# A change to a kernel

A Trainium2 kernel in Tile for eight cores. Each change is traced through the code before it is run; then its result is given, and at the end why.

## The inputs

From the reference program:

~~~python
kernel_name = 'mk_seq_postln_d1_jaxref_r8_c81600'
~~~

The reference program's inputs, by name, type and shape, before any split over the cores:

~~~text
L0_attn_x: bfloat16 [32, 256, 128]
L0_attn_Wq: bfloat16 [512, 128]
L0_attn_Wk: bfloat16 [512, 128]
L0_attn_Wv: bfloat16 [1024, 128]
L0_ffn_w1_w: bfloat16 [512, 128]
L0_ffn_w1_s: bfloat16 [512]
L0_ffn_w2_w: bfloat16 [512, 128]
L0_ffn_w2_s: bfloat16 [512]
L0_ffn_h1_w: bfloat16 [512, 512]
L0_ffn_h1_s: bfloat16 [512]
L0_ffn_h2_w: bfloat16 [512, 512]
L0_ffn_h2_s: bfloat16 [512]
L0_ffn_w3_w: bfloat16 [128, 512]
L0_ffn_w3_s: bfloat16 [128]
~~~

## The kernel

This version passes the check below.

~~~python
from concourse import bass, mybir
from concourse.libnrt import (
    PhysicalAddress,
    get_dma_mask_from_physical,
    logical_to_physical_core_id,
)
from concourse.masks import make_identity
AF = mybir.ActivationFunctionType
GELU = AF.Gelu_apprx_tanh
ALU = mybir.AluOpType
BF = mybir.dt.bfloat16
F32 = mybir.dt.float32
ET = mybir.EngineType
B, H, EPS = 4, 8, 1e-5
GROUPS = ((0, 1, 2), (3, 4, 5), (6, 7))
BANK = 2048
WARM = 24
ORDER = """
QK_0_0_2/v/0 QK_0_1_3/s/1 QK_0_1_1/v/2 QK_0_1_2/s/3 V_1_0_0/v/4 QK_0_0_3/s/5 V_1_1_0/v/6 V_0_0_1/s/7 V_2_1_1/s/0
QK_0_1_0/s/1 QK_0_0_1/v/2 FW_1/-/ QK_0_0_0/v/3 S_1_3/-/6 S_1_2/-/4 V_1_1_1/v/0 V_1_0_1/v/2 FW_0/-/ V_0_1_0/v/1
QK_1_0_1/v/3 V_0_0_0/s/0 S_1_1/-/6 S_1_0/-/4 FW3/-/ V_0_1_1/v/2 PP_1_2/-/0 QK_1_0_0/s/3 PP_1_1/-/6 S_0_2/-/4 S_0_1/-/0
PP_1_0/-/2 QK_1_0_3/s/6 S_0_3/-/4 QK_1_1_1/s/7 PS_1_1/-/ QK_1_1_0/s/0 PS_1_0/-/ V_2_0_0/v/1 QK_1_1_2/v/6 PP_0_1/-/2
QK_1_0_2/s/1 S_0_0/-/4 PS_1_2/-/ PP_0_2/-/6 PS_1_3/-/ QK_1_1_3/s/0 V_2_1_0/v/1 S_2_0/-/2 PS_0_1/-/ LNA_1/-/ S_2_1/-/4
PP_0_0/-/6 PS_0_0/-/ V_2_0_1/s/0 SC/-/ S_2_3/-/2 LNB_1/v/ PS_0_2/-/ V_3_1_0/s/1 V_3_0_0/v/4 PP_2_0/-/6 PS_0_3/-/
X1T_1/s/0 S_2_2/-/2 PP_2_2/-/4 L0_1_1/-/1,0 S_3_0/-/6 S_3_1/-/2 S_3_2/-/4 LNA_0/-/ V_3_0_1/s/1 PP_2_1/-/6 V_3_1_1/s/0
PP_3_0/-/2 L0_1_0/-/4,5 LNB_0/p/ PS_2_0/-/ S_3_3/-/6 PS_2_1/-/ PP_3_1/-/0 PS_2_2/-/ X1T_0/s/2 PS_2_3/-/ HS_3_0/-/3
L0_0_0/-/4,2 L0_0_1/-/6,5 H1_1_0/-/7 HS_3_1/-/ LNA_2/-/ H1_1_1/-/4 PP_3_2/-/0 FLAG/-/ H1_0_1/-/2 H1_0_0/-/6 LNB_2/v/
FLAGPE/-/7 HS_3_2/-/ FLAGV/-/ LNA_3/-/ LNB_3/-/ X1T_2/v/2 IF/-/ CC/-/ H2_0_0/-/4 H2_0_1/-/6 X1T_3/s/7 L0_2_0/-/0,1
L0_2_1/-/2,3 H2_1_1/-/5 L3_0/-/4 L0_3_1/-/6,0 L0_3_0/-/7,5 H2_1_0/-/1 H1_2_0/-/2 H1_2_1/-/6 L3_1/-/3 LNC_0/-/
H1_3_1/-/2 H2_2_0/-/1 H2_2_1/-/0 LND_0/-/ LNC_1/-/ H1_3_0/-/7 L3_2/-/6 H2J_0_1/-/5 H2J_0_0/-/7 LND_1/-/ GA_0/-/
LNC_2/-/ H2J_1_1/-/6 LND_2/-/ H2J_1_0/-/4 L3J_0/-/5 L3J_1/-/2 GA_1/-/ LNCJ_0/-/ LNCJ_1/-/ LNDJ_0/-/ GA_2/-/ LNDJ_1/-/
GA_3/-/
"""
HEADSUM = (4, 4, 4, 0)
def input_shard_spec():
    return {"L0_attn_x": (("core_a", "core_b", "hbm"), None, None)}
def kernel(tc, ins, outs):
    nc = tc.nc
    out = outs[0]
    x = ins["L0_attn_x"]
    with (
        tc.sbuf_pool(name="const", bufs=1) as cp,
        tc.sbuf_pool(name="work", bufs=2) as wp,
        tc.sbuf_pool(name="pt", bufs=14) as pp,
        tc.psum_pool(name="psum", bufs=1) as ps,
    ):
        uid = [0]
        def bank(b, shape, dt=F32):
            uid[0] += 1
            return ps.tile(shape, dt, name=f"ps{uid[0]}", tag=f"ps{uid[0]}", offset=b * BANK)
        xT = cp.tile([128, B, 256], BF, name="xT")
        xn = cp.tile([128, B, 2, 128], BF, name="xn")
        wqn = cp.tile([128, 4, 128], BF, name="wqn")
        wkn = cp.tile([128, 4, 128], BF, name="wkn")
        wqT = cp.tile([128, 512], BF, name="wqT")
        wkT = cp.tile([128, 512], BF, name="wkT")
        wvT = cp.tile([128, 8, 128], BF, name="wvT")
        wr = [cp.tile([128, 512], BF, name="w1r"), cp.tile([128, 512], BF, name="w2r")]
        hr = [cp.tile([128, 4, 512], BF, name="h1r"), cp.tile([128, 4, 512], BF, name="h2r")]
        w3r = cp.tile([128, 4, 128], BF, name="w3r")
        w1T = cp.tile([128, 512], BF, name="w1T")
        w2T = cp.tile([128, 512], BF, name="w2T")
        w3T = cp.tile([128, 4, 128], BF, name="w3T")
        srow = [cp.tile([128, n], BF, name=f"srow{i}") for i, n in enumerate((512, 512, 128))]
        scol = cp.tile([128, 2, 4], BF, name="scol")
        hs = cp.tile([128, 2, 4], F32, name="hs")
        def dmaT(o, i):
            nc.sync.dma_start(out=o, in_=i, transpose=True)
        def dma_srow(eng, i):
            sn = ins[f"L0_ffn_{('w1', 'w2', 'w3')[i]}_s"]
            eng.dma_start(out=srow[i][:], in_=sn.rearrange("(a o) -> a o", a=1).to_broadcast([128, sn.shape[0]]))
        zero = cp.tile([128, 128], BF, name="zero")
        nc.vector.memset(zero[:], 0.0)
        nc.sync.dma_start(out=wqn[:], in_=ins["L0_attn_Wq"].rearrange("(p c) d -> p c d", c=4))
        nc.scalar.dma_start(out=wkn[:], in_=ins["L0_attn_Wk"].rearrange("(p c) d -> p c d", c=4))
        warm = cp.tile([128, 1], F32, name="warm")
        nc.vector.memset(warm[:], 0.0)
        nc.scalar.activation(out=warm[:], in_=warm[:], func=AF.Exp)
        dmaT(xT[:, 0:2].rearrange("d b n -> d (b n)"), x[0:2].rearrange("b n d -> (b n) d"))
        dma_srow(nc.scalar, 0)
        dmaT(wvT[:].rearrange("i c d -> i (c d)"), ins["L0_attn_Wv"][:, :])
        dma_srow(nc.scalar, 1)
        dmaT(xT[:, 2:4].rearrange("d b n -> d (b n)"), x[2:4].rearrange("b n d -> (b n) d"))
        nc.scalar.dma_start(out=xn[:, 0:3], in_=x[0:3].rearrange("b (p j) d -> p b j d", p=128))
        dmaT(wr[0][:], ins["L0_ffn_w1_w"][:, :])
        dmaT(wr[1][:], ins["L0_ffn_w2_w"][:, :])
        dmaT(w3r[:], ins["L0_ffn_w3_w"][:, :])
        dma_srow(nc.sync, 2)
        dmaT(hr[0][:], ins["L0_ffn_h1_w"][:, :])
        dmaT(hr[1][:], ins["L0_ffn_h2_w"][:, :])
        for i in range(2):
            nc.sync.dma_start(out=scol[:, i], in_=ins[f"L0_ffn_h{i + 1}_s"].rearrange("(c p) -> p c", p=128))
        for r in range(2):
            nc.sync.dma_start(out=xn[64 * r : 64 * r + 64, 3], in_=x[3].rearrange("(j q r) d -> r q j d", j=2, r=2)[r])
        ident = cp.tile([128, 128], BF, name="ident")
        make_identity(nc, ident[:])
        kc = cp.tile([128, 4, 2], F32, name="kc")
        nc.gpsimd.memset(kc[:, :, 0:1], EPS)
        nc.gpsimd.memset(kc[:, :, 1:2], -0.5)
        ones = cp.tile([128, 1], BF, name="ones")
        nc.gpsimd.memset(ones[:], 1.0)
        V = cp.tile([128, B, 2, 8, 129], BF, name="V")
        nc.gpsimd.memset(V[:, :, :, :, 128:129].rearrange("p b m h o -> p (b m h) o"), 1.0)
        g = nc.gpsimd
        def fold_w(i):
            g.tensor_tensor(out=(w1T, w2T)[i][:], in0=wr[i][:], in1=srow[i][:], op=ALU.mult)
        def scales():
            g.tensor_scalar(out=hs[:, 0], in0=scol[:, 0], scalar1=0.5, scalar2=None, op0=ALU.mult)
            g.tensor_scalar(out=hs[:, 1], in0=scol[:, 1], scalar1=1.0, scalar2=None, op0=ALU.mult)
        def fold_w3():
            g.tensor_tensor(out=w3T[:], in0=w3r[:], in1=srow[2][:].unsqueeze(1).to_broadcast([128, 4, 128]), op=ALU.mult)
        def evac(o, i, eng):
            if eng == "v":
                nc.vector.tensor_copy(out=o, in_=i)
            else:
                nc.scalar.copy(out=o, in_=i)
        QT = cp.tile([128, 4, B, 256], BF, name="QT")
        KT = cp.tile([128, 4, B, 256], BF, name="KT")
        x1 = cp.tile([128, B, 2, 128], BF, name="x1")
        x1T = cp.tile([128, B, 2, 128], BF, name="x1T")
        recv = [cp.tile([128, 8, n, 2, 128], BF, name=f"recv{n}") for n in (2, 1)]
        yj = cp.tile([128, 2, 128], BF, name="yj")
        recv += [cp.tile([64, 7, 2, 128], BF, name=f"recvj{j}") for j in range(2)]
        R = cp.tile([128, B, 2, 8, 1], F32, name="R")
        def fl(t):
            return t.rearrange("p b j d -> p (b j) d")
        def fl2(t):
            return t.rearrange("p b j d -> p (b j d)")
        def xq(b):
            if b < 3:
                return xT[:, b, :].rearrange("d (p j) -> d j p", j=2)
            return xT[:, b, :].rearrange("d (j q r) -> d j r q", j=2, r=2)
        def xk(half):
            return xT[:, 2 * half : 2 * half + 2, :].rearrange("d b n -> d (b n)")
        def qk1(w, half, c, eng, bk):
            wT, dst = ((wqT, QT), (wkT, KT))[w]
            t = bank(bk, [128, 512])
            lhsT = wT[:, 128 * c : 128 * c + 128]
            if w == 1:
                nc.tensor.matmul(t[:], lhsT=lhsT, rhs=xk(half), start=True, stop=True)
            else:
                for i in range(2):
                    nc.tensor.matmul(t[:, 256 * i : 256 * i + 256], lhsT=lhsT, rhs=xq(2 * half + i), start=True, stop=True)
            evac(dst[:, c, 2 * half : 2 * half + 2].rearrange("p b n -> p (b n)"), t[:], eng)
        def v1(b, mb, k, eng, bk):
            t = bank(bk, [128, 4, 128])
            nc.tensor.matmul(t[:].rearrange("p c d -> p (c d)"), lhsT=xT[:, b, 128 * mb : 128 * mb + 128],
                             rhs=wvT[:, 4 * k : 4 * k + 4].rearrange("p c d -> p (c d)"), start=True, stop=True)
            evac(V[:, b, mb, 4 * k : 4 * k + 4, 0:128], t[:], eng)
        def ln_stats(srcs, eps_dve=False, sqrt_act=False):
            n = len(srcs)
            st = wp.tile([128, 4, 6], F32, tag="st", name="st", bufs=8)
            mv = wp.tile([128, 4, 2], F32, tag="mv", name="mv", bufs=8)
            rs = wp.tile([128, 4, 1], F32, tag="rs", name="rs", bufs=8)
            for j in range(n):
                nc.vector.bn_stats(out=st[:, j, :], in_=srcs[j])
            for j in range(n):
                nc.vector.bn_aggr(out=mv[:, j, :], in_=st[:, j, :])
            if sqrt_act:
                nc.scalar.activation(out=rs[:, 0:n], in_=mv[:, 0:n, 1:2], func=AF.Sqrt, bias=kc[:, 0, 0:1])
                nc.vector.reciprocal(out=rs[:, 0:n], in_=rs[:, 0:n])
                return mv, rs
            if eps_dve:
                nc.vector.tensor_scalar(out=rs[:, 0:n], in0=mv[:, 0:n, 1:2], scalar1=EPS, scalar2=None, op0=ALU.add)
            else:
                nc.gpsimd.tensor_tensor(out=rs[:, 0:n], in0=mv[:, 0:n, 1:2], in1=kc[:, 0:n, 0:1], op=ALU.add)
            nc.gpsimd.tensor_tensor(out=rs[:, 0:n], in0=rs[:, 0:n], in1=kc[:, 0:n, 1:2], op=ALU.pow)
            return mv, rs
        def ln_apply(srcs, dsts, mv, rs, e=nc.vector):
            for j in range(len(srcs)):
                e.tensor_scalar(out=dsts[j], in0=srcs[j], scalar1=mv[:, j, 0:1], scalar2=rs[:, j],
                                        op0=ALU.subtract, op1=ALU.mult)
        pts, zs, accs, lns = {}, {}, {}, {}
        def scores(b, c, bk):
            t = bank(bk, [128, 2, 2, 256])
            for mb in range(2):
                for hh in range(2):
                    sl = slice(64 * hh, 64 * hh + 64)
                    nc.tensor.matmul(t[:, hh, mb, :], lhsT=KT[sl, c, b, 128 * mb : 128 * mb + 128],
                                     rhs=QT[sl, c, b, :], start=True, stop=True)
            pt = pp.tile([128, 2, 2, 256], BF, tag="pt", name="pt")
            nc.scalar.activation(out=pt[:], in_=t[:], func=AF.Exp)
            pts[b, c] = pt
        def pv(b, gi, bk):
            g = GROUPS[gi]
            n = len(g)
            if b not in zs:
                zs[b] = wp.tile([128, 2, 8, 128], BF, tag="z", name="z", bufs=4)
            t = bank(bk, [128, 2, 512])
            for nb in range(2):
                for s, h in enumerate(g):
                    for mb in range(2):
                        nc.tensor.matmul(t[:, nb, 129 * s : 129 * s + 129],
                                         lhsT=pts[b, h // 2][:, h % 2, mb, 128 * nb : 128 * nb + 128],
                                         rhs=V[:, b, mb, h, :], start=(mb == 0), stop=(mb == 1))
            o = t[:, :, 0 : 129 * n].rearrange("p b (s d) -> p b s d", d=129)
            r = R[:, b, :, g[0] : g[0] + n]
            nc.vector.reciprocal(out=r, in_=o[:, :, :, 128:129])
            nc.vector.tensor_tensor(out=zs[b][:, :, g[0] : g[0] + n, :], in0=o[:, :, :, 0:128],
                                    in1=r.to_broadcast([128, 2, n, 128]), op=ALU.mult)
        zps = {}
        def poolsum(b, i):
            z, g = zs[b], nc.gpsimd
            if HEADSUM[b] == 1:
                if b not in zps:
                    zps[b] = wp.tile([128, 2, 4, 128], BF, tag="zp", name="zp")
                g.tensor_tensor(out=zps[b][:, :, 2 * i : 2 * i + 2], in0=z[:, :, 4 * i : 4 * i + 2], in1=z[:, :, 4 * i + 2 : 4 * i + 4], op=ALU.add)
                return
            if b not in zps:
                zps[b] = wp.tile([128, 2, 4, 128], F32, tag="zq", name="zq", bufs=4)
            q = zps[b]
            if i < 2:
                g.tensor_tensor(out=q[:, :, 2 * i : 2 * i + 2], in0=z[:, :, 4 * i : 4 * i + 2], in1=z[:, :, 4 * i + 2 : 4 * i + 4], op=ALU.add)
            elif i == 2:
                g.tensor_tensor(out=q[:, :, 0:2], in0=q[:, :, 0:2], in1=q[:, :, 2:4], op=ALU.add)
            else:
                a = wp.tile([128, 2, 128], F32, tag="acc", name="acc", bufs=4)
                g.tensor_tensor(out=a[:], in0=q[:, :, 0, :], in1=q[:, :, 1, :], op=ALU.add)
                g.tensor_tensor(out=a[:], in0=a[:], in1=xn[:, b], op=ALU.add)
                accs[b] = a
        def headsum(b, gi, bk=None):
            if gi == 0:
                accs[b] = bank(bk, [128, 2, 128])
                nc.tensor.matmul(accs[b][:], lhsT=ident[:], rhs=xn[:, b], start=True, stop=False)
            if HEADSUM[b] == 1:
                parts, end = [zps[b][:, :, k, :] for k in (2 * gi, 2 * gi + 1)], gi == 1
            else:
                parts, end = [zs[b][:, :, h, :] for h in GROUPS[gi]], gi == 2
            for k, z in enumerate(parts):
                nc.tensor.matmul(accs[b][:], lhsT=ident[:], rhs=z, start=False, stop=(end and k == len(parts) - 1))
        def acc(b):
            return [accs[b][:, j, :] for j in range(2)]
        def ln1_a(b):
            lns[b] = ln_stats(acc(b), eps_dve=True)
        def ln1_b(b, eng):
            ln_apply(acc(b), [x1[:, b, j, :] for j in range(2)], *lns[b], nc.gpsimd if eng == "p" else nc.vector)
        g0 = cp.tile([128, 4, B, 256], BF, name="g0")
        g1 = cp.tile([128, 4, B, 256], BF, name="g1")
        g2 = cp.tile([128, 4, B, 256], BF, name="g2")
        def x1t(b, eng, bk):
            t = bank(bk, [128, 2, 128], BF)
            for j in range(2):
                nc.tensor.transpose(t[:, j, :], x1[:, b, j, :], ident[:])
            evac(x1T[:, b], t[:], eng)
        def l0(b, c, banks):
            gate(x1T[:, b].rearrange("p j d -> p (j d)"), g0[:, 2 * c : 2 * c + 2, b, :], c, banks)
        def gate(rhs, dst, c, banks):
            ta = bank(banks[0], [128, 2, 256])
            tb = bank(banks[1], [128, 2, 256])
            for t, w in ((ta, w1T), (tb, w2T)):
                for k in range(2):
                    o = 128 * (2 * c + k)
                    nc.tensor.matmul(t[:, k, :], lhsT=w[:, o : o + 128], rhs=rhs, start=True, stop=True)
            th = wp.tile([128, 2, 256], F32, tag="th", name="th", bufs=4)
            nc.scalar.activation(out=th[:], in_=ta[:], func=AF.Tanh, scale=0.5)
            sl = wp.tile([128, 2, 256], F32, tag="sl", name="sl", bufs=4)
            nc.vector.scalar_tensor_tensor(out=sl[:], in0=th[:], scalar=1.0, in1=ta[:], op0=ALU.add, op1=ALU.mult)
            nc.vector.tensor_tensor(out=dst, in0=sl[:], in1=tb[:], op=ALU.mult)
        def hidden(src, dst, i, b, op, bk, lo=0, hi=256):
            t = bank(bk, [128, 2, hi - lo])
            for k in range(2):
                o = 128 * (2 * op + k)
                for ic in range(4):
                    nc.tensor.matmul(t[:, k, :], lhsT=hr[i][:, ic, o : o + 128], rhs=src[:, ic, b, lo:hi],
                                     start=(ic == 0), stop=(ic == 3))
            for k in range(2):
                nc.scalar.activation(out=dst[:, 2 * op + k, b, lo:hi], in_=t[:, k, :], func=GELU, scale=hs[:, i, 2 * op + k : 2 * op + k + 1])
        ln2 = {}
        def l3(blocks, bk):
            n = len(blocks)
            t = bank(bk, [128, n, 128])
            for i, (b, j) in enumerate(blocks):
                if n == 1:
                    nc.tensor.matmul(t[:, i, :], lhsT=ident[:], rhs=x1[:, b, j, :], start=True, stop=False)
                for ic in range(4):
                    nc.tensor.matmul(t[:, i, :], lhsT=g2[:, ic, b, 128 * j : 128 * j + 128],
                                     rhs=w3T[:, ic, :], start=(ic == 0 and n > 1), stop=(ic == 3))
            ln2[blocks[0]] = [t, blocks]
        def ln2_a(key):
            t, blocks = ln2[key]
            if len(blocks) > 1:
                r = wp.tile([128, 2, 128], F32, tag="r2", name="r2", bufs=4)
                nc.vector.tensor_tensor(out=r[:], in0=t[:], in1=x1[:, key[0]], op=ALU.add)
                t = r
            srcs = [t[:, i, :] for i in range(len(blocks))]
            last = key == (3, 1)
            if last:
                nc.scalar.activation(out=warm[:], in_=kc[:, 0, 0:1], func=AF.Sqrt)
            ln2[key] = [srcs, blocks, ln_stats(srcs, eps_dve=True, sqrt_act=last)]
        def ln2_b(key):
            srcs, blocks, mr = ln2[key]
            dsts = [yj[:, j, :] if b == 3 else recv[b // 2][:, 0, b % 2, j, :] for b, j in blocks]
            ln_apply(srcs, dsts, *mr)
        fi = cp.tile([1, 1], mybir.dt.int32, name="fi")
        f3 = cp.tile([128, 1], BF, name="f3")
        fps = []
        def flag_rows():
            Rf = R[:].rearrange("p a b c o -> p (a b c o)")
            f1 = wp.tile([128, 64], F32, tag="f1", name="f1")
            f2 = wp.tile([128, 64], F32, tag="f2", name="f2")
            nc.vector.tensor_scalar(out=f1[:], in0=Rf, scalar1=1e-24, scalar2=None, op0=ALU.is_ge)
            nc.vector.scalar_tensor_tensor(out=f2[:], in0=Rf, scalar=1e24, in1=f1[:], op0=ALU.is_le, op1=ALU.mult)
            nc.vector.tensor_reduce(out=f3[:], in_=f2[:], axis=mybir.AxisListType.X, op=ALU.min)
        def flag_count(bk):
            fps.append(bank(bk, [1, 1]))
            nc.tensor.matmul(fps[0][:], lhsT=f3[:], rhs=ones[:], start=True, stop=True)
        def flag_value():
            nc.vector.tensor_scalar(out=fi[:], in0=fps[0][:], scalar1=127.5, scalar2=None, op0=ALU.is_lt)
        def exact_attention(b, c, z):
            qs = wp.tile([128, 256], BF, tag="qs", name="qs")
            ks = wp.tile([128, 256], BF, tag="ks", name="ks")
            nc.vector.tensor_copy(out=qs[:], in_=QT[:, bass.ds(c, 1), bass.ds(b, 1), :].rearrange("p c b n -> p (c b n)"))
            nc.vector.tensor_copy(out=ks[:], in_=KT[:, bass.ds(c, 1), bass.ds(b, 1), :].rearrange("p c b n -> p (c b n)"))
            for hh in range(2):
                sl, h = slice(64 * hh, 64 * hh + 64), bass.ds(2 * c + hh, 1)
                for nb in range(2):
                    t = bank(0, [128, 256])
                    nc.tensor.matmul(t[:], lhsT=qs[sl, 128 * nb : 128 * nb + 128], rhs=ks[sl, :], start=True, stop=True)
                    nm = wp.tile([128, 1], F32, tag="nm", name="nm")
                    nc.vector.tensor_reduce(out=nm[:], in_=t[:], axis=mybir.AxisListType.X, op=ALU.max)
                    nc.vector.tensor_scalar(out=nm[:], in0=nm[:], scalar1=-1.0, scalar2=None, op0=ALU.mult)
                    pn = wp.tile([128, 256], BF, tag="pn", name="pn")
                    nc.scalar.activation(out=pn[:], in_=t[:], func=AF.Exp, bias=nm[:, 0:1])
                    tt = bank(1, [128, 2, 128], BF)
                    for mb in range(2):
                        nc.tensor.transpose(tt[:, mb, :], pn[:, 128 * mb : 128 * mb + 128], ident[:])
                    pm = wp.tile([128, 2, 128], BF, tag="pm", name="pm")
                    nc.vector.tensor_copy(out=pm[:], in_=tt[:])
                    o = bank(2, [128, 129])
                    for mb in range(2):
                        nc.tensor.matmul(o[:], lhsT=pm[:, mb, :], rhs=V[:, bass.ds(b, 1), mb, h, :].rearrange("p b h d -> p (b h d)"),
                                         start=(mb == 0), stop=(mb == 1))
                    r = wp.tile([128, 1], F32, tag="rr", name="rr")
                    nc.vector.reciprocal(out=r[:], in_=o[:, 128:129])
                    nc.vector.tensor_scalar(out=z[:, nb, h, :].rearrange("p h d -> p (h d)"), in0=o[:, 0:128], scalar1=r[:, 0:1], scalar2=None, op0=ALU.mult)
        def exact_x1():
            with tc.For_i(0, B, 1) as b:
                z = wp.tile([128, 2, 8, 128], BF, tag="z", name="z", bufs=4)
                with tc.For_i(0, 4, 1) as c:
                    exact_attention(b, c, z)
                a = bank(3, [128, 2, 128])
                nc.tensor.matmul(a[:], lhsT=ident[:], rhs=xn[:, bass.ds(b, 1)].rearrange("p b j d -> p (b j) d"), start=True, stop=False)
                for h in range(H):
                    nc.tensor.matmul(a[:], lhsT=ident[:], rhs=z[:, :, h, :], start=False, stop=(h == H - 1))
                srcs = [a[:, j, :] for j in range(2)]
                xs = wp.tile([128, 2, 128], BF, tag="xs", name="xs")
                ln_apply(srcs, [xs[:, j, :] for j in range(2)], *ln_stats(srcs))
                nc.vector.tensor_copy(out=x1[:, bass.ds(b, 1)].rearrange("p b j d -> p (b j) d"), in_=xs[:])
                ffn_hidden(b, xs)
        def ffn_hidden(b, xs):
            t = bank(0, [128, 2, 128], BF)
            for j in range(2):
                nc.tensor.transpose(t[:, j, :], xs[:, j, :], ident[:])
            xt = wp.tile([128, 1, 2, 128], BF, tag="xt", name="xt")
            nc.vector.tensor_copy(out=xt[:, 0], in_=t[:])
            nc.scalar.copy(out=x1T[:, bass.ds(b, 1)], in_=xt[:])
            gs = [wp.tile([128, 4, 1, 256], BF, tag=f"gs{i}", name=f"gs{i}", bufs=1) for i in range(2)]
            for c in range(2):
                gate(xt[:, 0].rearrange("p j d -> p (j d)"), gs[0][:, 2 * c : 2 * c + 2, 0, :], c, (1, 2))
            for op in range(2):
                hidden(gs[0], gs[1], 0, 0, op, 3)
            nc.scalar.copy(out=g0[:, :, bass.ds(b, 1), :], in_=gs[0][:])
            nc.scalar.copy(out=g1[:, :, bass.ds(b, 1), :], in_=gs[1][:])
        outv = out.rearrange("(r b) (p j) d -> b p r (j d)", b=B, p=128)
        outj = out.rearrange("(r b) (j q t) d -> b j q r (t d)", b=B, j=2, t=2)
        slots = [recv[0][:, 1:8], recv[1][:, 1:8], recv[2][:], recv[3][:]]
        def chunk_sends(i, slot):
            if i < 2:
                return [(recv[i][:, slot + 1].rearrange("p b j d -> p (b j d)"), recv[i][:, 0].rearrange("p b j d -> p (b j d)"))]
            return [(recv[i][:, slot, r], yj[64 * r : 64 * r + 64, i - 2, :]) for r in range(2)]
        def chunk_store(i):
            if i < 2:
                for b in range(2 - i):
                    nc.sync.dma_start(out=outv[2 * i + b], in_=recv[i][:, :, b].rearrange("p s j d -> p s (j d)"))
            else:
                nc.sync.dma_start(out=outj[3][i - 2][:, 1:8, :], in_=recv[i][:].rearrange("q s r d -> q s (r d)"))
        def gather(cc, i):
            for arm in tc.SwitchCoreId([ET.Pool, ET.SP]):
                me = arm.logical % 8
                base = arm.logical - me
                p0 = logical_to_physical_core_id(base, arm.node_id_4, trn_type="TRN2")
                if me == 0:
                    if i == 0:
                        cc.wait_entry_barrier(synchronizes=slots)
                    tot = 0
                    for r in range(1, 8):
                        src = logical_to_physical_core_id(base + r, arm.node_id_4, trn_type="TRN2")
                        tot += len(chunk_sends(i, 0)) * bin(get_dma_mask_from_physical(src, p0)).count("1")
                    cc.wait_inc(cc.sems[i], tot, acquire=[slots[i]])
                    chunk_store(i)
                else:
                    pa0 = PhysicalAddress.from_phys(p0, node_id=arm.node_id_4)
                    m = get_dma_mask_from_physical(arm.pa.phys, p0)
                    for dst, src in chunk_sends(i, me - 1):
                        cc.remote_dma(dst, src, remote_sem=cc.sems[i], pid=pa0.pnc, routing_id=pa0.rid, dma_engine_mask=m)
        with tc.manual_schedule(engines={ET.PE, ET.Activation, ET.DVE, ET.Pool, ET.SP}):
            heat = bank(7, [128, 128])
            for _ in range(WARM):
                nc.tensor.matmul(heat[:], lhsT=zero[:], rhs=zero[:], start=True, stop=True)
            def wtrans(src, dst, bk, eng):
                t = bank(bk, [128, 8, 128], BF)
                for c in range(4):
                    nc.tensor.transpose(t[:, c, :], src[:, c, :], ident[:])
                evac(dst[:].rearrange("d (p c) -> d c p", c=4), t[:, 0:4, :], eng)
            wtrans(wqn, wqT, 6, "s")
            wtrans(wkn, wkT, 7, "v")
            pieces = {
                "QK": lambda a, e, k: qk1(a[1], a[0], a[2], e, k[0]),
                "V": lambda a, e, k: v1(a[0], a[1], a[2], e, k[0]),
                "S": lambda a, e, k: scores(a[0], a[1], k[0]),
                "PP": lambda a, e, k: pv(a[0], a[1], k[0]),
                "PS": lambda a, e, k: poolsum(a[0], a[1]),
                "HS": lambda a, e, k: headsum(a[0], a[1], *k),
                "LNA": lambda a, e, k: ln1_a(a[0]),
                "LNB": lambda a, e, k: ln1_b(a[0], e),
                "FW": lambda a, e, k: fold_w(a[0]),
                "FW3": lambda a, e, k: fold_w3(),
                "SC": lambda a, e, k: scales(),
                "X1T": lambda a, e, k: x1t(a[0], e, k[0]),
                "L0": lambda a, e, k: l0(a[0], a[1], k),
                "H1": lambda a, e, k: hidden(g0, g1, 0, a[0], a[1], k[0]),
                "H2": lambda a, e, k: hidden(g1, g2, 1, a[0], a[1], k[0]),
                "H2J": lambda a, e, k: hidden(g1, g2, 1, 3, a[1], k[0], 128 * a[0], 128 * a[0] + 128),
                "L3": lambda a, e, k: l3([(a[0], 0), (a[0], 1)], k[0]),
                "L3J": lambda a, e, k: l3([(3, a[0])], k[0]),
                "LNC": lambda a, e, k: ln2_a((a[0], 0)),
                "LND": lambda a, e, k: ln2_b((a[0], 0)),
                "LNCJ": lambda a, e, k: ln2_a((3, a[0])),
                "LNDJ": lambda a, e, k: ln2_b((3, a[0])),
                "GA": lambda a, e, k: gather(cc, a[0]),
                "FLAG": lambda a, e, k: flag_rows(),
                "FLAGPE": lambda a, e, k: flag_count(k[0]),
                "FLAGV": lambda a, e, k: flag_value(),
            }
            order = [item.split("/") for item in ORDER.split()]
            order = [(n.split("_")[0], [int(v) for v in n.split("_")[1:]], e, [int(v) for v in k.split(",") if v]) for n, e, k in order]
            cut = [n for n, *_ in order].index("IF")
            for n, a, e, k in order[:cut]:
                pieces[n](a, e, k)
            flag = nc.values_load(fi[0:1, 0:1], min_val=0, max_val=1)
            with tc.If(flag > 0, preferred_fallthrough_block=False):
                exact_x1()
            coll = [n for n, *_ in order].index("CC")
            for n, a, e, k in order[cut + 1 : coll]:
                pieces[n](a, e, k)
            with tc.collective(replica_groups=[list(range(8))], shared_outs=slots, sems=4) as cc:
                for n, a, e, k in order[coll + 1 :]:
                    pieces[n](a, e, k)
                for j in range(2):
                    o = out[3].rearrange("(j q r) d -> j r q d", j=2, r=2)[j]
                    for r in range(2):
                        nc.scalar.dma_start(out=o[r], in_=yj[64 * r : 64 * r + 64, j, :])
~~~

## The check

Each version is built for the chip and then run in the instruction-level simulator with its race detector on. The run must end, and the outputs must be finite and agree with the reference within bounds. A version can fail by a data race, a semaphore race, a deadlock, NaN or inf, wrong values, a read of memory that it has not written, or a refusal by the build. The simulator fills memory that was never written with NaN and refuses most reads of bytes that still belong to an earlier tile. Tile gives a tile its slot at its first write; tiles of one tag take their slots in the order in which the code first writes them, while other ready work may be reordered; a deadlock over slots is found when the kernel is built.

## Change 1, to the kernel above

~~~diff
--- before.py
+++ after.py
@@ -16,20 +16,20 @@
 BANK = 2048
 WARM = 24
 ORDER = """
-QK_0_0_2/v/0 QK_0_1_3/s/1 QK_0_1_1/v/2 QK_0_1_2/s/3 V_1_0_0/v/4 QK_0_0_3/s/5 V_1_1_0/v/6 V_0_0_1/s/7 V_2_1_1/s/0
-QK_0_1_0/s/1 QK_0_0_1/v/2 FW_1/-/ QK_0_0_0/v/3 S_1_3/-/6 S_1_2/-/4 V_1_1_1/v/0 V_1_0_1/v/2 FW_0/-/ V_0_1_0/v/1
-QK_1_0_1/v/3 V_0_0_0/s/0 S_1_1/-/6 S_1_0/-/4 FW3/-/ V_0_1_1/v/2 PP_1_2/-/0 QK_1_0_0/s/3 PP_1_1/-/6 S_0_2/-/4 S_0_1/-/0
-PP_1_0/-/2 QK_1_0_3/s/6 S_0_3/-/4 QK_1_1_1/s/7 PS_1_1/-/ QK_1_1_0/s/0 PS_1_0/-/ V_2_0_0/v/1 QK_1_1_2/v/6 PP_0_1/-/2
-QK_1_0_2/s/1 S_0_0/-/4 PS_1_2/-/ PP_0_2/-/6 PS_1_3/-/ QK_1_1_3/s/0 V_2_1_0/v/1 S_2_0/-/2 PS_0_1/-/ LNA_1/-/ S_2_1/-/4
-PP_0_0/-/6 PS_0_0/-/ V_2_0_1/s/0 SC/-/ S_2_3/-/2 LNB_1/v/ PS_0_2/-/ V_3_1_0/s/1 V_3_0_0/v/4 PP_2_0/-/6 PS_0_3/-/
-X1T_1/s/0 S_2_2/-/2 PP_2_2/-/4 L0_1_1/-/1,0 S_3_0/-/6 S_3_1/-/2 S_3_2/-/4 LNA_0/-/ V_3_0_1/s/1 PP_2_1/-/6 V_3_1_1/s/0
-PP_3_0/-/2 L0_1_0/-/4,5 LNB_0/p/ PS_2_0/-/ S_3_3/-/6 PS_2_1/-/ PP_3_1/-/0 PS_2_2/-/ X1T_0/s/2 PS_2_3/-/ HS_3_0/-/3
-L0_0_0/-/4,2 L0_0_1/-/6,5 H1_1_0/-/7 HS_3_1/-/ LNA_2/-/ H1_1_1/-/4 PP_3_2/-/0 FLAG/-/ H1_0_1/-/2 H1_0_0/-/6 LNB_2/v/
-FLAGPE/-/7 HS_3_2/-/ FLAGV/-/ LNA_3/-/ LNB_3/-/ X1T_2/v/2 IF/-/ CC/-/ H2_0_0/-/4 H2_0_1/-/6 X1T_3/s/7 L0_2_0/-/0,1
-L0_2_1/-/2,3 H2_1_1/-/5 L3_0/-/4 L0_3_1/-/6,0 L0_3_0/-/7,5 H2_1_0/-/1 H1_2_0/-/2 H1_2_1/-/6 L3_1/-/3 LNC_0/-/
-H1_3_1/-/2 H2_2_0/-/1 H2_2_1/-/0 LND_0/-/ LNC_1/-/ H1_3_0/-/7 L3_2/-/6 H2J_0_1/-/5 H2J_0_0/-/7 LND_1/-/ GA_0/-/
-LNC_2/-/ H2J_1_1/-/6 LND_2/-/ H2J_1_0/-/4 L3J_0/-/5 L3J_1/-/2 GA_1/-/ LNCJ_0/-/ LNCJ_1/-/ LNDJ_0/-/ GA_2/-/ LNDJ_1/-/
-GA_3/-/
+QK_0_0_3/s/0 QK_0_1_0/v/1 QK_0_1_3/s/2 QK_0_0_2/s/3 V_1_1_0/v/4 V_0_0_1/s/5 QK_0_1_2/s/6 V_2_1_1/v/7 V_1_0_0/s/0
+QK_0_0_0/s/1 QK_0_1_1/v/2 QK_0_0_1/v/3 S_1_3/-/4 S_1_2/-/6 QK_1_0_1/v/0 V_1_0_1/v/1 V_1_1_1/v/2 V_0_0_0/s/3 FW_1/-/
+V_0_1_1/v/0 S_1_1/-/4 S_1_0/-/6 FW_0/-/ V_0_1_0/v/1 PP_1_2/-/2 QK_1_0_0/s/0 PP_1_1/-/4 S_0_1/-/6 S_0_2/-/2 PP_1_0/-/0
+QK_1_1_0/s/4 S_0_3/-/6 QK_1_1_1/s/5 V_2_1_0/v/2 QK_1_0_3/s/3 PS_1_1/-/ V_2_0_0/v/4 PP_0_1/-/0 PS_1_0/-/ QK_1_1_3/s/2
+S_0_0/-/6 PP_0_2/-/4 QK_1_0_2/s/3 PS_1_2/-/ QK_1_1_2/v/2 S_2_0/-/0 S_2_1/-/6 PS_1_3/-/ PS_0_1/-/ LNA_1/-/ PP_0_0/-/4
+LNB_1/v/ SC/-/ V_2_0_1/s/3 S_2_3/-/0 PS_0_0/-/ V_3_1_0/s/2 PS_0_2/-/ V_3_0_0/v/6 PP_2_0/-/4 X1T_1/s/3 PS_0_3/-/
+S_2_2/-/0 PP_2_2/-/6 L0_1_1/-/2,3 LNA_0/-/ S_3_1/-/4 S_3_0/-/0 PP_2_1/-/6 S_3_2/-/4 LNB_0/p/ PS_2_0/-/ V_3_0_1/s/2
+V_3_1_1/s/3 PP_3_0/-/0 L0_1_0/-/4,5 S_3_3/-/6 PP_3_1/-/2 X1T_0/s/0 HS_3_0/-/1 L0_0_0/-/4,0 L0_0_1/-/6,5 PS_2_1/-/
+H1_1_0/-/7 HS_3_1/-/ PS_2_2/-/ PS_2_3/-/ FH_1_3/-/ LNA_2/-/ PP_3_2/-/2 H1_1_1/-/4 FLAG/-/ H1_0_0/-/0 H1_0_1/-/6
+LNB_2/v/ FLAGPE/-/7 FLAGV/-/ FW3/-/ HS_3_2/-/ LNA_3/-/ X1T_2/v/0 LNB_3/-/ IF/-/ H2_0_1/-/4 H2_0_0/-/6 X1T_3/v/7
+L0_2_0/-/0,1 L0_2_1/-/2,3 L0_3_0/-/5,4 FH_1_2/-/ FH_1_0/-/ CC/-/ L3_0/-/7 H2_1_1/-/6 L0_3_1/-/0,1 H2_1_0/-/2
+H1_2_1/-/3 H1_2_0/-/6 L3_1/-/0 LNC_1/-/ FH_1_1/-/ H1_3_1/-/5 H2_2_0/-/6 LNC_0/-/ H2_2_1/-/4 H1_3_0/-/5 L3_2/-/2
+H2J_0_0/-/3 H2J_0_1/-/1 H2J_1_0/-/0 LND_1/-/ H2J_1_1/-/3 LND_0/-/ GA_0/-/ LNC_2/-/ LND_2/-/ L3J_0/-/2 GA_1/-/
+LNCJ_0/-/ L3J_1/-/7 LNCJ_1/-/ LNDJ_0/-/ LNDJ_1/-/ GA_2/-/ GA_3/-/
 """
 HEADSUM = (4, 4, 4, 0)
 def input_shard_spec():
@@ -61,13 +61,14 @@
         w1T = cp.tile([128, 512], BF, name="w1T")
         w2T = cp.tile([128, 512], BF, name="w2T")
         w3T = cp.tile([128, 4, 128], BF, name="w3T")
-        srow = [cp.tile([128, n], BF, name=f"srow{i}") for i, n in enumerate((512, 512, 128))]
+        srow = [cp.tile([128, n], BF, name=f"srow{i}") for i, n in enumerate((512, 512, 128, 512))]
         scol = cp.tile([128, 2, 4], BF, name="scol")
+        h2T = cp.tile([128, 4, 512], BF, name="h2T")
         hs = cp.tile([128, 2, 4], F32, name="hs")
         def dmaT(o, i):
             nc.sync.dma_start(out=o, in_=i, transpose=True)
         def dma_srow(eng, i):
-            sn = ins[f"L0_ffn_{('w1', 'w2', 'w3')[i]}_s"]
+            sn = ins[f"L0_ffn_{('w1', 'w2', 'w3', 'h2')[i]}_s"]
             eng.dma_start(out=srow[i][:], in_=sn.rearrange("(a o) -> a o", a=1).to_broadcast([128, sn.shape[0]]))
         zero = cp.tile([128, 128], BF, name="zero")
         nc.vector.memset(zero[:], 0.0)
@@ -90,6 +91,7 @@
         dmaT(hr[1][:], ins["L0_ffn_h2_w"][:, :])
         for i in range(2):
             nc.sync.dma_start(out=scol[:, i], in_=ins[f"L0_ffn_h{i + 1}_s"].rearrange("(c p) -> p c", p=128))
+        dma_srow(nc.sync, 3)
         for r in range(2):
             nc.sync.dma_start(out=xn[64 * r : 64 * r + 64, 3], in_=x[3].rearrange("(j q r) d -> r q j d", j=2, r=2)[r])
         ident = cp.tile([128, 128], BF, name="ident")
@@ -107,6 +109,8 @@
         def scales():
             g.tensor_scalar(out=hs[:, 0], in0=scol[:, 0], scalar1=0.5, scalar2=None, op0=ALU.mult)
             g.tensor_scalar(out=hs[:, 1], in0=scol[:, 1], scalar1=1.0, scalar2=None, op0=ALU.mult)
+        def fold_h2(ic):
+            g.tensor_tensor(out=h2T[:, ic, :], in0=hr[1][:, ic, :], in1=srow[3][:], op=ALU.mult)
         def fold_w3():
             g.tensor_tensor(out=w3T[:], in0=w3r[:], in1=srow[2][:].unsqueeze(1).to_broadcast([128, 4, 128]), op=ALU.mult)
         def evac(o, i, eng):
@@ -256,13 +260,16 @@
             sl = wp.tile([128, 2, 256], F32, tag="sl", name="sl", bufs=4)
             nc.vector.scalar_tensor_tensor(out=sl[:], in0=th[:], scalar=1.0, in1=ta[:], op0=ALU.add, op1=ALU.mult)
             nc.vector.tensor_tensor(out=dst, in0=sl[:], in1=tb[:], op=ALU.mult)
-        def hidden(src, dst, i, b, op, bk, lo=0, hi=256):
+        def hidden(src, dst, i, b, op, bk, lo=0, hi=256, w=None):
             t = bank(bk, [128, 2, hi - lo])
             for k in range(2):
                 o = 128 * (2 * op + k)
                 for ic in range(4):
-                    nc.tensor.matmul(t[:, k, :], lhsT=hr[i][:, ic, o : o + 128], rhs=src[:, ic, b, lo:hi],
+                    nc.tensor.matmul(t[:, k, :], lhsT=(w or hr[i])[:, ic, o : o + 128], rhs=src[:, ic, b, lo:hi],
                                      start=(ic == 0), stop=(ic == 3))
+            if w:
+                nc.scalar.activation(out=dst[:, 2 * op : 2 * op + 2, b, lo:hi], in_=t[:], func=GELU)
+                return
             for k in range(2):
                 nc.scalar.activation(out=dst[:, 2 * op + k, b, lo:hi], in_=t[:, k, :], func=GELU, scale=hs[:, i, 2 * op + k : 2 * op + k + 1])
         ln2 = {}
@@ -415,12 +422,13 @@
                 "LNB": lambda a, e, k: ln1_b(a[0], e),
                 "FW": lambda a, e, k: fold_w(a[0]),
                 "FW3": lambda a, e, k: fold_w3(),
+                "FH": lambda a, e, k: fold_h2(a[1]),
                 "SC": lambda a, e, k: scales(),
                 "X1T": lambda a, e, k: x1t(a[0], e, k[0]),
                 "L0": lambda a, e, k: l0(a[0], a[1], k),
                 "H1": lambda a, e, k: hidden(g0, g1, 0, a[0], a[1], k[0]),
                 "H2": lambda a, e, k: hidden(g1, g2, 1, a[0], a[1], k[0]),
-                "H2J": lambda a, e, k: hidden(g1, g2, 1, 3, a[1], k[0], 128 * a[0], 128 * a[0] + 128),
+                "H2J": lambda a, e, k: hidden(g1, g2, 1, 3, a[1], k[0], 128 * a[0], 128 * a[0] + 128, h2T),
                 "L3": lambda a, e, k: l3([(a[0], 0), (a[0], 1)], k[0]),
                 "L3J": lambda a, e, k: l3([(3, a[0])], k[0]),
                 "LNC": lambda a, e, k: ln2_a((a[0], 0)),
~~~

### Trace

1. The hunks in order.
 - `ORDER` is rewritten: pieces move, PSUM banks and evacuation engines change, and `FH_1_0` to `FH_1_3` are added.
 - `srow` gains a fourth row of 512 BF, and `h2T` [128,4,512] BF is added to pool `const`.
 - `dma_srow` learns `'h2'`, and `dma_srow(nc.sync, 3)` is issued after the `scol` loads.
 - `fold_h2(ic)` is a Pool multiply from `hr[1]` and `srow[3]` into `h2T`.
 - `hidden` takes `w`. With `w` it does one ACTIVATE over both k and no scale.
 - `H2J` passes `h2T`, and `pieces` gains `"FH"`.

2. Do the attention inputs exist before each score? QK_a_b_c means half a, Q for b=0 and K for b=1, head pair c.
 - S_1_3 follows QK_0_0_3 and QK_0_1_3. S_1_2 follows QK_0_0_2 and QK_0_1_2. S_1_1 and S_1_0 follow QK_0_1_1, QK_0_0_1, QK_0_0_0 and QK_0_1_0.
 - S_2_0 has QK_1_0_0 and QK_1_1_0. S_2_1 has QK_1_0_1 and QK_1_1_1. S_2_3 has QK_1_0_3 and QK_1_1_3. S_2_2 has QK_1_0_2 and QK_1_1_2. Batch 3 uses the same half.
 - PP_1_2 (heads 6,7) needs pts(1,3), V_1_0_1 and V_1_1_1, all earlier. PP_0_1 needs S_0_1, S_0_2 and all four V_0 pieces; V_0_1_0 is the last and precedes it. PP_2_2 needs S_2_3, V_2_0_1 and V_2_1_1. PP_3_1 needs S_3_1, S_3_2 and all four V_3 pieces.
 Every producer is traced first.

3. Pool `pt` has 14 slots for 16 scores. The fifteenth is S_3_2, taking the slot of S_1_3, last read by PP_1_2 long before. The sixteenth, S_3_3, takes that of S_1_2, read by PP_1_1. No slot cycle arises.

4. Head sums: PS_1_1 adds heads 4,5 to 6,7, after PP_1_2 and PP_1_1. PS_1_0 needs heads 0 to 3 and follows PP_1_0. PS_0_1 follows PP_0_1 and PP_0_2, while PS_0_0 follows PP_0_0. PS_2_0 follows PP_2_0 and PP_2_1, and PS_2_1 follows PP_2_2. Each `PS_b_2`, `PS_b_3` and LNA comes later in that order. FLAG reads all of `R` after PP_3_2, the last of the twelve PP pieces.

5. Is a PSUM tile overwritten before its last read? S and PP tiles are 4 KiB, two banks; QK, V, L0, H1 and H2 fill one.
 - Most tiles are evacuated inside their own piece. The long-lived ones decide.
 - accs[3] is in bank 1 from HS_3_0 to LNB_3. The pieces between use 4,0 / 6,5 / 7 / 2-3 / 4 / 0 / 6 / 7 / 0, never 1. Its accumulation group is thus not cleared by another start. The next user of bank 1 is the exact path, or L0_2_0.
 - FLAGPE in bank 7 is read by the next piece.
 - L3_0 in bank 7 lives to LNC_0. Between them banks 6, 0, 1, 2, 3, 6, 0, 5 and 6 are used.
 - L3_1 in bank 0 is read at once by LNC_1.
 - L3_2 in bank 2 lives to LNC_2, with 3, 1, 0, 3 between. L3J_0 takes bank 2 after that, and L3J_1 takes bank 7.
 All close.

6. What does the `tc.If` body disturb? It uses banks 0 to 3 and rewrites x1, x1T, g0 and g1. At `IF` no PSUM tile is waiting to be read, since `LNB_3` has read bank 1 and X1T_2 is evacuated. All H2 pieces follow `IF`, so they see the rewritten g1. `h2T[:, 3]` is written before it and is not touched inside.

7. FFN order: FW_1 and FW_0 precede L0_1_1. SC precedes H1_1_0. L0_0_0 and L0_0_1 precede H1_0_0. FW3 precedes L3_0. L0_3_0 and L0_3_1 precede H1_3_1. H1_2_1 and H1_2_0 precede H2_2_0. H1_3_0 precedes H2J_0_0.
 For `h2T`, H2J reads all four `ic`. FH_1_3, FH_1_2, FH_1_0 and FH_1_1 are all traced before H2J_0_0, and the lambda passes `a[1]`, so indices 3, 2, 0, 1 cover it.

8. Is the fold the same arithmetic? The old scale is per output feature: partition p of block 2*op+k, from `"(c p) -> p c"` times 1.0. `hr[1][:, ic, :]` has outputs on the free axis, and `srow[3]` holds h2_s along that axis on every partition. So h2T[in, ic, out] = w * s[out], and the scale commutes with the sum over inputs. One extra bf16 rounding is added, as w1, w2 and w3 already take. The 0.5 factor belongs to h1, still applied through `hs[:, 0]`.

9. Operand legality: `t` is [128,2,128] F32 and `dst[:, 2 * op : 2 * op + 2, b, lo:hi]` is also [128,2,128]. ScalarE reads PSUM and writes SBUF. The Pool multiply touches only SBUF. The new DMA reads the same BF source as `scol`, so HWDGE does no cast. `w or hr[i]` and `if w:` test a tile's truth; no printed line makes such an object false or refuses the test.

10. Collective: LND_1 and LND_0 precede GA_0, LND_2 precedes GA_1, and LNDJ_0 and LNDJ_1 precede GA_2 and GA_3. On core 0 the SP store in GA_0 needs the peers' sends, which follow their own LND pieces. FH_1_1 is before GA_0. The semaphore totals are unchanged. The Sqrt warm-up in LNCJ_1 follows the last GELU.

11. Does SBUF still hold it? In bytes per partition:
 - const: inputs and weights 24576, srow 3328, h2T 4096, zero and ident 512, V 16512, QT and KT 16384, x1 and x1T 4096, recv and yj 19968, R 256, g0 to g2 24576. That is 114304, with about 224 of small tiles.
 - work: z 16384, zq 16384, acc 4096, th and sl 16384, r2 4096, gs 4096, f1/f2 1024, qs/ks 2048, pn, pm, xs, xt 4096, statistics about 1408. That is 70016.
 - pt: 28672.
 The sum is 213216 if every tag reserves all its `bufs`. The Trainium skill's page on SBUF gives 224 KiB less 16 KiB, about 208 KiB, or 212992. That is 224 bytes over.

12. Is that reservation certain? `zq`, `acc` and `r2` ask for 4 slots but only 3 tiles of each are ever traced; `f1` and `f2` ask for 2 and use 1. If only used slots take space, at least 4096 + 1024 + 1024 + 512 come off and at most about 206560 remain, which fits. The printed lines do not settle how unused slots are counted, and the limit is itself given as approximate.

13. Weighing: no order, bank, slot or value fault was found. The riskiest new access is H2J's read of `h2T`, closed by `FH_1_1` standing before `H2J_0_0`. The one open danger is a refusal for space, on a margin of a few hundred bytes under the strictest count. The forecast leans to a pass, with a build refusal as the alternative.

Verdict before the run: it passes the check (chance of passing: 64 in 100).

### Result

The version was refused by the build.

~~~text
ValueError: Not enough space for pool "pt" with 28 kb per partition, max_allocated=0 in MemoryType.SB. There was 27.625 kb per partition left
Pool allocated at kernel.py:53
~~~

## Why change 1 failed

Another version passed the same check. Against the failing version:

~~~diff
--- before.py
+++ after.py
@@ -41,7 +41,7 @@
     with (
         tc.sbuf_pool(name="const", bufs=1) as cp,
         tc.sbuf_pool(name="work", bufs=2) as wp,
-        tc.sbuf_pool(name="pt", bufs=14) as pp,
+        tc.sbuf_pool(name="pt", bufs=12) as pp,
         tc.psum_pool(name="psum", bufs=1) as ps,
     ):
         uid = [0]
~~~

The build stops at `tc.sbuf_pool(name="pt", bufs=14)`. One `pt` tile, `[128, 2, 2, 256]` in BF, takes 2048 bytes per partition, so the pool asks for 28672, the 28 kb of the message. Only 27.625 kb, 28288 bytes, was left: 384 short.

The change used that space in pool `const`. `h2T` `[128, 4, 512]` BF adds 4096 bytes and the fourth `srow` row of 512 adds 1024, together 5120 per partition. Without them 33408 bytes would be left and `pt` would fit. Nothing in `work` or `pt` grew.

The deciding rule is the message's: a pool's size, here tile size times `bufs` summed over its tags, must fit what is left. The skill's SBUF page gives about 208 KiB usable, which agrees with the result.

Hunk 1 sets `bufs=12`, 24576 bytes, leaving 3712 spare. This cures the shortage. Sixteen scores then share 12 slots: `S_3_1`, `S_3_0`, `S_3_2` and `S_3_3` reuse the slots of `S_1_3`, `S_1_2`, `S_1_1` and `S_1_0`, whose readers `PP_1_2`, `PP_1_1` and `PP_1_0` come much earlier in `ORDER`.

On a chip. The build refuses this version, so no program exists and nothing reaches a chip.

The trace in hindsight. Step 12 went wrong. Step 11 had added up 213216 bytes against 212992, 224 over, and step 12 set it aside with "If only used slots take space". That was assumed. Its counter-sum of 206560 takes away slots that the code requests outright: `bufs=4` on `zq`, `acc` and `r2`, and the default `bufs=2` on `f1` and `f2`. Tiles of one tag share `bufs` slots, each sized to the largest tile, which points to full reservation.

Step 12 also noted that the limit is given as approximate. That is true of the skill's wording, but it gives no reason to lean to a pass: 224 KiB less 16 KiB is 212992, and the sum was above it. Recounted, the terms of step 11 hold. The message puts the shortage at 384, 160 bytes more than the 224 of step 11, and the printed text does not say where they lie. Step 13 then leaned to a pass against the trace's own total. Without the 5120 added bytes the same sum is 208096, which fits and so matches the kernel that passed.

To carry over. When a change adds resident SBUF tiles to a nearly full kernel, add every SBUF pool that is open at the same time, as tile bytes times the full `bufs` of each tag (tags without `offset=`), against about 212,800 bytes per partition on trn2. Take a total over the limit as a refusal, and do not discount slots that the code requests but never fills.
